# A change to a kernel

A Trainium2 kernel in raw Bass. Each change is traced through the code before it is run; then its result is given, and at the end why.

## The inputs

The reference program's inputs, by name, type and shape:

~~~text
L0_attn_out: float32 [16, 512, 128]
L0_attn_W_write: float32 [128, 128]
L0_attn_W_read: float32 [128, 128]
L0_attn_decay: float32 [2]
L0_attn_log_alpha: float32 [2]
L0_ffn_router_w: float32 [8, 128]
L0_ffn_w1: float32 [8, 256, 128]
L0_ffn_b1: float32 [8, 256]
L0_ffn_w2: float32 [8, 128, 256]
L0_ffn_b2: float32 [8, 128]
L0_c: float32 [16, 128]
L0_wmod: float32 [128, 768]
~~~

## The kernel

This version passes the check below.

~~~python
from contextlib import ExitStack
import concourse.bass as bass
from concourse import mybir
F32 = mybir.dt.float32
F32R = mybir.dt.float32r
U32 = mybir.dt.uint32
ALU = mybir.AluOpType
ACT = mybir.ActivationFunctionType
P = 128
EPS = 1e-5
GATE_FLOOR = 0.25
E_CONST = 2.718281828459045
SA, CA, GA, SB, CB, GB = range(6)
HALVES = 2
class Batch:
    def __init__(self, pair, k=0):
        self.n = pair * 2 + k
        self.par = k % 2
        self.half = pair + k // 2
    def next(self):
        later = Batch(0, 0)
        later.n, later.par, later.half = self.n + 1, 1 - self.par, self.half + self.par
        return later
def wait(engine, semaphore, value):
    if isinstance(value, int) and value <= 0:
        return
    engine.wait_ge(semaphore, value)
def stand_alone(engine, passed):
    engine.sem_inc(passed, 1)
def adaln_retention_moe(nc, x, w_write, w_read, decay, log_alpha, router_w, w1, b1, w2, b2, c, wmod, out):
    B, T, D = x.shape
    H = decay.shape[0]
    DH = D // H
    E, F = b1.shape
    NC = T // P
    NM = 6
    EH = E * HALVES
    assert D == P and F == HALVES * P and T == 512 and H == 2 and EH == 16 and B % 2 == 0
    LAST = (B - 4) // 2
    PIECES = 4
    EP = E // PIECES
    combine_dram = nc.dram_tensor("combine_rows", [2, NC, E, P], F32, kind="Internal").ap()
    with ExitStack() as ctx:
        def sb(name, shape, dt=F32):
            return ctx.enter_context(nc.sbuf_tensor(name, shape, dt))
        def psum(name, shape):
            return ctx.enter_context(nc.psum_tensor(name, shape, F32))
        def sem(name):
            return ctx.enter_context(nc.semaphore(name))
        ident = sb("ident", [P, P])
        ones = sb("ones", [P, P])
        minus_half = sb("minus_half", [P, 4])
        eps_tile = sb("eps_tile", [P, 4])
        zeros = sb("zeros", [P, 4])
        e_base = sb("e_base", [P, 4])
        lag = sb("lag", [P, NC * P])
        steps = sb("steps", [P, 3 * P])
        back = sb("back", [P, 3 * DH])
        expert_ids = sb("expert_ids", [P, NC, E])
        same_head = sb("same_head", [P, 3, P])
        mask = sb("mask", [P, H, NC * P])
        wk_decay = sb("wk_decay", [P, 3, P])
        rk_decay = sb("rk_decay", [P, 3 * P])
        decay_all = sb("decay_all", [P, H])
        decay_row = sb("decay_row", [P, 1])
        alpha_row = sb("alpha_row", [P, 1])
        dtmp = sb("dtmp", [P, 4, 3])
        gelu_warm = sb("gelu_warm", [P, 3])
        loggam = sb("loggam", [P, 3])
        chunk_decay = sb("chunk_decay", [P, 1])
        c_sb = sb("c_sb", [B, P])
        silu_c = sb("silu_c", [B, 4, P])
        silu_ct = sb("silu_ct", [P, B])
        wmod_sb = sb("wmod_sb", [P, NM * P])
        mods = sb("mods", [P, B, NM])
        gate_tmp = sb("gate_tmp", [P, 2, 4, B])
        ww_sb = sb("ww_sb", [P, P])
        wr_sb = sb("wr_sb", [P, P])
        rw_sb = sb("rw_sb", [E, P])
        b1_sb = sb("b1_sb", [EH, P])
        b2_sb = sb("b2_sb", [E, P])
        wwt = sb("wwt", [P, P])
        wrt = sb("wrt", [P, P])
        rwt = sb("rwt", [P, E])
        b1t = sb("b1t", [P, EH])
        b2t = sb("b2t", [P, E])
        w1_raw = sb("w1_raw", [P, EH, P])
        w2_raw = sb("w2_raw", [P, E, F])
        w1_hi = sb("w1_hi", [P, EH, P], F32R)
        w1_lo = sb("w1_lo", [P, EH, P], F32R)
        w2_hi = sb("w2_hi", [P, EH, P], F32R)
        w2_lo = sb("w2_lo", [P, EH, P], F32R)
        cur = sb("cur", [P, 2, NM])
        x_in = sb("x_in", [P, 2, T])
        stats = sb("stats", [P, 2, NC, 6])
        moments = sb("moments", [P, 2, NC, 2])
        var_eps = sb("var_eps", [P, 2, NC])
        rstd = sb("rstd", [P, 2, NC])
        minus_mean = sb("minus_mean", [P, 2, NC])
        xhat = sb("xhat", [P, 2, T])
        h_t = sb("h_t", [P, 1 + T])
        ga_h = sb("ga_h", [P, T])
        v_sb = sb("v_sb", [P, T])
        kept = sb("kept", [P, H, T])
        wk_g = sb("wk_g", [P, 3 * P])
        rk_g = sb("rk_g", [P, 3 * P])
        state = sb("state", [P, 3, P])
        r_t = sb("r_t", [P, T])
        z_t = sb("z_t", [P, T])
        x1 = sb("x1", [P, 2, T])
        h2 = sb("h2", [P, T])
        h2_hi = sb("h2_hi", [P, 2, T], F32R)
        h2_lo = sb("h2_lo", [P, 2, T], F32R)
        logits = sb("logits", [P, NC, E])
        top_val = sb("top_val", [P, NC, 8])
        top_idx = sb("top_idx", [P, NC, 8], U32)
        top_f = sb("top_f", [P, NC, 2])
        gap = sb("gap", [P, NC])
        gap_exp = sb("gap_exp", [P, NC])
        gap_sum = sb("gap_sum", [P, NC])
        probs = sb("probs", [P, 2, NC])
        hot = sb("hot", [P, 2, NC, E])
        combine = sb("combine", [P, NC, E])
        combine_t = sb("combine_t", [NC * E, P])
        combine_all = sb("combine_all", [P, 2, NC, E, P])
        g = sb("g", [P, 4, T])
        g_hi = sb("g_hi", [P, 4, T], F32R)
        g_lo = sb("g_lo", [P, 4, T], F32R)
        y_w = sb("y_w", [P, 2, T])
        y_sum = sb("y_sum", [P, T])
        f_t = sb("f_t", [P, T])
        out_sb = sb("out_sb", [P, 2, T])
        ps_mid = [psum(f"ps_mid{i}", [P, T]) for i in range(2)]
        ps_y = [psum(f"ps_y{i}", [P, T]) for i in range(2)]
        bank0 = psum("bank0", [P, T])
        bank1 = psum("bank1", [P, T])
        bank2 = psum("bank2", [P, T])
        bank3 = psum("bank3", [P, T])
        N_SMALL = 6
        N_DECAY = 1 + 2 * H
        s_small = sem("small_loaded")
        s_c = sem("c_loaded")
        s_decay = sem("decay_loaded")
        w1_loaded = sem("w1_loaded")
        w2_loaded = sem("w2_loaded")
        x_loaded = [sem(f"x_loaded{i}") for i in range(2)]
        s_pool = sem("pool_const")
        s_act = sem("act_const")
        s_dve = sem("dve_const")
        s_dve0 = sem("dve_setup_steps")
        s_turn = sem("small_weights_turned")
        s_mask = sem("masks_ready")
        x_rows = x.rearrange("b (c p) d -> b p c d", p=P)
        out_rows = out.rearrange("b (c p) d -> b p c d", p=P)
        def chunks(ap):
            return ap.rearrange("p (c d) -> p c d", d=P)
        combine_loaded = [[sem(f"combine_loaded{i}_{j}") for j in range(PIECES)] for i in range(2)]
        out_stored = [sem(f"out_stored{i}") for i in range(2)]
        combine_stored = sem("combine_stored")
        xhat_turned = sem("xhat_turned")
        scores_ready = sem("scores_ready")
        wk_turned = sem("wk_turned")
        values_ready = sem("values_ready")
        updates_ready = sem("updates_ready")
        reads_ready = sem("reads_ready")
        mixed_ready = sem("mixed_ready")
        z_turned = sem("z_turned")
        xhat2_turned = sem("xhat2_turned")
        logits_ready = sem("logits_ready")
        combine_turned = sem("combine_turned")
        ffn_turned = sem("ffn_turned")
        weights_turned = sem("weights_turned")
        weights_hi = sem("weights_hi")
        weights_lo = sem("weights_lo")
        mid_ready = sem("mid_ready")
        y_parts = sem("y_parts")
        h_ready = sem("h_ready")
        values_copied = sem("values_copied")
        reads_copied = sem("reads_copied")
        h2_ready = sem("h2_ready")
        h2_hi_ready = sem("h2_hi_ready")
        combine_copied = sem("combine_copied")
        g_ready = sem("g_ready")
        g_hi_ready = sem("g_hi_ready")
        cur_ready = sem("cur_ready")
        ln_stats = [sem(f"ln_stats{i}") for i in range(2)]
        ln_moments = [sem(f"ln_moments{i}") for i in range(2)]
        scores_masked = sem("scores_masked")
        wk_scaled = sem("wk_scaled")
        updates_masked = sem("updates_masked")
        states_ready = sem("states_ready")
        z_ready = sem("z_ready")
        x1_ready = sem("x1_ready")
        h2_lo_ready = sem("h2_lo_ready")
        logits_copied = sem("logits_copied")
        router_step = sem("router_step")
        dve_passed = sem("dve_passed")
        sp_passed = sem("sp_passed")
        gap_ready = sem("gap_ready")
        hot_scaled = sem("hot_scaled")
        combine_ready = sem("combine_ready")
        g_lo_ready = sem("g_lo_ready")
        y_weighted = sem("y_weighted")
        f_scaled = sem("f_scaled")
        out_ready = sem("out_ready")
        eps_added = [sem(f"eps_added{i}") for i in range(2)]
        rstd_ready = [sem(f"rstd_ready{i}") for i in range(2)]
        normalized = [sem(f"normalized{i}") for i in range(2)]
        pool_passed = sem("pool_passed")
        rk_scaled = sem("rk_scaled")
        ga_h_ready = sem("ga_h_ready")
        gap_exp_ready = sem("gap_exp_ready")
        y_added = sem("y_added")
        ROUTER_STEPS = 7
        START = 12
        PREPARE = ({11: (0, 1), 12: (2, 3), 14: (4, 5)}, {0: (6, 7)})
        def first(a):
            return isinstance(a.n, int) and a.n == 0
        def blocks_of(q):
            hi, lo = (w1_hi, w1_lo) if q < 4 else (w2_hi, w2_lo)
            es = slice(4 * (q % 4), 4 * (q % 4) + 4)
            return (ps_mid + ps_y)[q % 4], hi[:, es, :], lo[:, es, :]
        def run_slots(engine, slot):
            slot(None, None, Batch(0, 0), None, PREPARE[0])
            slot(None, Batch(0, 0), Batch(0, 1), None, PREPARE[1])
            slot(Batch(0, 0), Batch(0, 1), Batch(0, 2), None)
            for k in (1, 2):
                slot(Batch(0, k), Batch(0, k + 1), Batch(0, k + 2), Batch(0, k - 1))
            with engine.Fori(1, LAST, 1) as pair:
                for k in (1, 2):
                    slot(Batch(pair, k), Batch(pair, k + 1), Batch(pair, k + 2), Batch(pair, k - 1))
            slot(Batch(LAST, 1), Batch(LAST, 2), Batch(LAST, 3), Batch(LAST, 0))
            slot(Batch(LAST, 2), Batch(LAST, 3), None, Batch(LAST, 1))
            slot(Batch(LAST, 3), None, None, Batch(LAST, 2))
            slot(None, None, None, Batch(LAST, 3))
        with nc.Block() as block:
            @block.sync
            def _(sp):
                sp.dma_start(chunks(x_in[:, 0, :]), x_rows[0]).then_inc(x_loaded[0], 16)
                sp.dma_start(c_sb[:], c).then_inc(s_c, 16)
                sp.dma_start(wmod_sb[:], wmod).then_inc(s_small, 16)
                for dst, src in ((ww_sb, w_write), (wr_sb, w_read), (rw_sb, router_w), (b2_sb, b2)):
                    sp.dma_start(dst[:], src).then_inc(s_small, 16)
                sp.dma_start(b1_sb[:], b1.rearrange("e (a f) -> (e a) f", a=HALVES)).then_inc(s_small, 16)
                sp.dma_start(chunks(x_in[:, 1, :]), x_rows[1]).then_inc(x_loaded[1], 16)
                for q in range(4):
                    es = slice(4 * q, 4 * q + 4)
                    sp.dma_start(w1_raw[:, es, :],
                                 w1.rearrange("e (a f) h -> f (e a) h", a=HALVES)[:, es, :]).then_inc(w1_loaded, 16)
                for q in range(4):
                    es = slice(2 * q, 2 * q + 2)
                    sp.dma_start(w2_raw[:, es, :], w2.rearrange("e h f -> h e f")[:, es, :]).then_inc(w2_loaded, 16)
                def hold(semaphore, value):
                    wait(sp, semaphore, value)
                    stand_alone(sp, sp_passed)
                def load_x(a):
                    hold(x1_ready, a.n - 1)
                    sp.dma_start(chunks(x_in[:, a.par, :]), x_rows[a.n]).then_inc(x_loaded[a.par], 16)
                def store(f):
                    hold(out_ready, f.n + 1)
                    sp.dma_start(out_rows[f.n], chunks(out_sb[:, f.par, :])).then_inc(out_stored[f.par], 16)
                def spread_combine(a):
                    hold(combine_copied, a.n + 1)
                    for j in range(PIECES):
                        hold(combine_loaded[a.par][j], 16 * a.half)
                    sp.dma_start(combine_dram[a.par].rearrange("c e t -> (c e) t"),
                                 combine_t[:]).then_inc(combine_stored, 16)
                    hold(combine_stored, 16 * (a.n + 1))
                    hold(y_weighted, E * (a.n - 1))
                    for j in range(PIECES):
                        es = slice(j * EP, (j + 1) * EP)
                        sp.dma_start(combine_all[:, a.par, :, es, :],
                                     combine_dram[a.par, :, es, :].partition_broadcast(P)).then_inc(
                                         combine_loaded[a.par][j], 16)
                def slot(b, late, early, f, prepare={}):
                    if f is not None:
                        store(f)
                    if isinstance(late, Batch) and early is not None and not (isinstance(early.n, int) and early.n == B - 1):
                        load_x(early.next())
                    if late is not None:
                        spread_combine(late)
                run_slots(sp, slot)
                for i in range(2):
                    sp.wait_ge(out_stored[i], 16 * (B // 2))
            @block.tensor
            def _(pe):
                mm, turn = nc.tensor.matmul, nc.tensor.transpose
                def w1_block(m, k):
                    if k == 0:
                        if isinstance(m.n, int) and m.n == 0:
                            pe.wait_ge(weights_lo, 8)
                        pe.wait_ge(h2_hi_ready, m.n + 1)
                        pe.wait_ge(h2_lo_ready, m.n + 1)
                    wait(pe, g_hi_ready, EH * m.n + k - 1)
                    dst = ps_mid[k % 2][:]
                    mm(dst, w1_hi[:, k, :], h2_hi[:, m.par, :], start=True, stop=False)
                    mm(dst, w1_hi[:, k, :], h2_lo[:, m.par, :], start=False, stop=False)
                    mm(dst, w1_lo[:, k, :], h2_hi[:, m.par, :], start=False, stop=True).then_inc(mid_ready, 1)
                def w2_block(b, k):
                    e = k // 2
                    if k % 2 == 0:
                        wait(pe, y_weighted, E * b.n + e - 1)
                    pe.wait_ge(g_lo_ready, EH * b.n + k + 1)
                    dst = ps_y[e % 2][:]
                    mm(dst, w2_hi[:, k, :], g_hi[:, k % 4, :], start=(k % 2 == 0), stop=False)
                    mm(dst, w2_hi[:, k, :], g_lo[:, k % 4, :], start=False, stop=False)
                    mm(dst, w2_lo[:, k, :], g_hi[:, k % 4, :], start=False, stop=(k % 2 == 1)).then_inc(y_parts, 1)
                def turn_four(dst, src, done):
                    for i in range(NC):
                        last = turn(dst[:, i * P:(i + 1) * P], src[:, i * P:(i + 1) * P], ident[:])
                    last.then_inc(done, 1)
                def turn_xhat(a):
                    pe.wait_ge(normalized[0], a.n + 1)
                    wait(pe, z_ready, a.n)
                    turn_four(bank0, xhat[:, 0, :], xhat_turned)
                def turn_ffn(f, late):
                    pe.wait_ge(f_scaled, f.n + 1)
                    if late is not None:
                        pe.wait_ge(values_copied, late.n + 1)
                    else:
                        pe.wait_ge(logits_copied, B)
                    turn_four(bank1, f_t, ffn_turned)
                def scores(a):
                    pe.wait_ge(h_ready, a.n + 1)
                    wait(pe, h2_hi_ready, a.n)
                    wait(pe, reads_copied, a.n)
                    for i in range(NC):
                        for h in range(H):
                            rows = slice(h * DH, (h + 1) * DH)
                            last = mm([bank2, bank3][h][:, i * P:(i + 1) * P], h_t[rows, i * P:(i + 1) * P],
                                      h_t[rows, i * P + 1:(i + 1) * P + 1], start=True, stop=True)
                    last.then_inc(scores_ready, 1)
                    for i in range(NC - 1):
                        last = turn(bank0[:, i * P:(i + 1) * P], h_t[:, i * P:(i + 1) * P], ident[:])
                    last.then_inc(wk_turned, 1)
                def values(a):
                    wait(pe, logits_copied, a.n)
                    for i in range(NC):
                        last = mm(bank1[:, i * P:(i + 1) * P], h_t[:, i * P + 1:(i + 1) * P + 1], wwt[:],
                                  start=True, stop=True)
                    last.then_inc(values_ready, 1)
                def updates(a):
                    pe.wait_ge(wk_scaled, a.n + 1)
                    pe.wait_ge(values_copied, a.n + 1)
                    pe.wait_ge(scores_masked, a.n + 1)
                    for i in range(NC - 1):
                        last = mm(bank2[:, i * P:(i + 1) * P], wk_g[:, i * P:(i + 1) * P], v_sb[:, i * P:(i + 1) * P],
                                  start=True, stop=True)
                    last.then_inc(updates_ready, 1)
                def reads(a):
                    pe.wait_ge(states_ready, 2 * (a.n + 1))
                    wait(pe, combine_copied, a.n)
                    pe.wait_ge(rk_scaled, a.n + 1)
                    for i in range(NC):
                        cols = slice(i * P, (i + 1) * P)
                        if i:
                            mm(bank3[:, cols], state[:, i - 1, :], rk_g[:, (i - 1) * P:i * P], start=True, stop=False)
                        for h in range(H):
                            last = mm(bank3[h * DH:(h + 1) * DH, cols], v_sb[:, i * P + h * DH:i * P + (h + 1) * DH],
                                      kept[:, h, cols], start=(i == 0), stop=True)
                    last.then_inc(reads_ready, 1)
                def mix(a):
                    pe.wait_ge(reads_copied, a.n + 1)
                    mm(bank0[:], wrt[:], r_t[:], start=True, stop=True).then_inc(mixed_ready, 1)
                def turn_z(a):
                    pe.wait_ge(z_ready, a.n + 1)
                    wait(pe, out_ready, a.n - 1)
                    turn_four(bank1, z_t, z_turned)
                def turn_xhat2(a):
                    pe.wait_ge(normalized[1], a.n + 1)
                    turn_four(bank2, xhat[:, 1, :], xhat2_turned)
                def router(a):
                    pe.wait_ge(h2_ready, a.n + 1)
                    for i in range(NC):
                        last = mm(bank1[:, i * E:(i + 1) * E], h2[:, i * P:(i + 1) * P], rwt[:], start=True, stop=True)
                    last.then_inc(logits_ready, 1)
                def turn_combine(a, early):
                    pe.wait_ge(combine_ready, a.n + 1)
                    if early is not None:
                        pe.wait_ge(scores_masked, early.n + 1)
                    turn(bank3[0:NC * E, 0:P], combine[:].rearrange("p c e -> p (c e)"),
                         ident[:]).then_inc(combine_turned, 1)
                def turn_weights(q):
                    bank, _, _ = blocks_of(q)
                    pe.wait_ge(w1_loaded if q < 4 else w2_loaded, 64)
                    wait(pe, weights_lo, q - 3)
                    for j in range(4):
                        eh = 4 * (q % 4) + j
                        src = w1_raw[:, eh, :] if q < 4 else w2_raw[:, eh // 2, (eh % 2) * P:(eh % 2 + 1) * P]
                        last = turn(bank[:, j * P:(j + 1) * P], src, ident[:])
                    last.then_inc(weights_turned, 1)
                early_parts = {10: turn_xhat, 12: scores, 13: values}
                late_parts = {1: reads, 2: mix, 4: turn_z, 9: turn_xhat2, 11: router}
                def slot(b, late, early, f, prepare={}):
                    for k in range(EH):
                        for q in prepare.get(k, ()):
                            turn_weights(q)
                        if b is not None and k + 2 < EH:
                            w1_block(b, k + 2)
                        elif late is not None and b is not None and k + 2 >= EH:
                            w1_block(late, k + 2 - EH)
                        elif late is not None and b is None and k == START:
                            w1_block(late, 0)
                            w1_block(late, 1)
                        if late is not None and k in late_parts:
                            late_parts[k](late)
                        if early is not None and k in early_parts:
                            early_parts[k](early)
                        if late is not None and k == 14:
                            turn_combine(late, early)
                        if f is not None and k == 3:
                            turn_ffn(f, late)
                        if b is not None:
                            w2_block(b, k)
                        if early is not None and k == 15:
                            updates(early)
                pe.wait_ge(s_pool, 2)
                pe.wait_ge(s_small, 16 * N_SMALL)
                nc.tensor.transpose(bank2[:, 0:P], ww_sb[:], ident[:])
                nc.tensor.transpose(bank2[:, P:2 * P], wr_sb[:], ident[:])
                nc.tensor.transpose(bank2[:, 256:256 + E], rw_sb[:], ident[0:E, 0:E])
                nc.tensor.transpose(bank2[:, 272:272 + EH], b1_sb[:], ident[0:EH, 0:EH])
                nc.tensor.transpose(bank2[:, 288:288 + E], b2_sb[:], ident[0:E, 0:E]).then_inc(s_turn, 1)
                pe.wait_ge(s_dve, 3)
                nc.tensor.transpose(bank3[:, NM * B:(NM + 1) * B], silu_c[:, 3, :], ident[0:B, 0:B]).then_inc(s_turn, 1)
                pe.wait_ge(s_dve, 4)
                for j in range(NM):
                    last = nc.tensor.matmul(bank3[:, j * B:(j + 1) * B], wmod_sb[:, j * P:(j + 1) * P], silu_ct[:],
                                            start=True, stop=True)
                last.then_inc(s_turn, 1)
                run_slots(pe, slot)
            @block.scalar
            def _(act):
                def hidden(m, k):
                    s = EH * m.n + k
                    act.wait_ge(mid_ready, s + 1)
                    wait(act, g_lo_ready, s - 3)
                    nc.scalar.activation(g[:, k % 4, :], ps_mid[k % 2][:], ACT.Gelu,
                                         bias=b1t[:, k:k + 1]).then_inc(g_ready, 1)
                    wait(act, y_parts, s - 3)
                    nc.scalar.activation(g_hi[:, k % 4, :], ps_mid[k % 2][:], ACT.Gelu,
                                         bias=b1t[:, k:k + 1]).then_inc(g_hi_ready, 1)
                def modulated_h(a):
                    act.wait_ge(xhat_turned, a.n + 1)
                    act.wait_ge(cur_ready, a.n + 1)
                    wait(act, values_ready, a.n)
                    wait(act, rk_scaled, a.n)
                    wait(act, ga_h_ready, a.n)
                    nc.scalar.activation(h_t[:, 1:1 + T], bank0[:], ACT.Identity, bias=cur[:, a.par, SA:SA + 1],
                                         scale=cur[:, a.par, CA:CA + 1]).then_inc(h_ready, 1)
                def copy_values(a):
                    act.wait_ge(values_ready, a.n + 1)
                    wait(act, reads_ready, a.n)
                    nc.scalar.activation(v_sb[:], bank1[:], ACT.Copy).then_inc(values_copied, 1)
                def copy_reads(a):
                    act.wait_ge(reads_ready, a.n + 1)
                    wait(act, mixed_ready, a.n)
                    nc.scalar.activation(r_t[:], bank3[:], ACT.Copy).then_inc(reads_copied, 1)
                def modulated_h2(a):
                    act.wait_ge(xhat2_turned, a.n + 1)
                    wait(act, logits_ready, a.n)
                    wait(act, h2_lo_ready, a.n)
                    bias, scale = cur[:, a.par, SB:SB + 1], cur[:, a.par, CB:CB + 1]
                    nc.scalar.activation(h2[:], bank2[:], ACT.Identity, bias=bias, scale=scale).then_inc(h2_ready, 1)
                    wait(act, mid_ready, EH * (a.n - 1))
                    nc.scalar.activation(h2_hi[:, a.par, :], bank2[:], ACT.Identity, bias=bias,
                                         scale=scale).then_inc(h2_hi_ready, 1)
                def copy_combine(a):
                    act.wait_ge(combine_turned, a.n + 1)
                    wait(act, combine_stored, 16 * a.n)
                    nc.scalar.activation(combine_t[:], bank3[0:NC * E, 0:P], ACT.Copy).then_inc(combine_copied, 1)
                def weights_high(q):
                    bank, hi, _ = blocks_of(q)
                    act.wait_ge(weights_turned, q + 1)
                    nc.scalar.activation(hi, chunks(bank[:]), ACT.Copy).then_inc(weights_hi, 1)
                early_parts = {10: modulated_h, 13: copy_values}
                late_parts = {1: copy_reads, 9: modulated_h2, 14: copy_combine}
                def slot(b, late, early, f, prepare={}):
                    for k in range(EH):
                        for q in prepare.get(k, ()):
                            weights_high(q)
                        if b is not None and k + 2 < EH:
                            hidden(b, k + 2)
                        elif late is not None and b is not None and k + 2 >= EH:
                            hidden(late, k + 2 - EH)
                        elif late is not None and b is None and k == START:
                            hidden(late, 0)
                            hidden(late, 1)
                        if late is not None and k in late_parts:
                            late_parts[k](late)
                        if early is not None and k in early_parts:
                            early_parts[k](early)
                act.dma_start(decay_all[:], decay.partition_broadcast(P)).then_inc(s_decay, 16)
                for h in range(H):
                    rows = slice(h * DH, (h + 1) * DH)
                    act.dma_start(decay_row[rows, :], decay[h:h + 1].partition_broadcast(DH)).then_inc(s_decay, 16)
                    act.dma_start(alpha_row[rows, :], log_alpha[h:h + 1].partition_broadcast(DH)).then_inc(s_decay, 16)
                act.wait_ge(s_decay, 16 * N_DECAY)
                nc.scalar.activation(dtmp[:, 0, 0:H], decay_all[:], ACT.Exp, scale=-1.0)
                nc.scalar.activation(dtmp[:, 0, H:H + 1], decay_row[:], ACT.Exp, scale=-1.0)
                nc.scalar.activation(alpha_row[:], alpha_row[:], ACT.Exp).then_inc(s_act, 1)
                act.wait_ge(s_c, 16)
                nc.scalar.activation(silu_c[:, 0, :], c_sb[:], ACT.Exp, scale=-1.0).then_inc(s_act, 1)
                act.wait_ge(s_dve, 1)
                nc.scalar.activation(loggam[:], dtmp[:, 2, :], ACT.Ln).then_inc(s_act, 1)
                act.wait_ge(s_act, 3)
                act.wait_ge(s_dve, 2)
                for h in range(H):
                    nc.scalar.activation(mask[:, h, :], lag[:], ACT.Exp, scale=loggam[:, h:h + 1]).then_inc(s_act, 1)
                act.wait_ge(s_pool, 4)
                for h in range(H):
                    nc.scalar.activation(wk_decay[:, :, h * DH:(h + 1) * DH],
                                         back[:].rearrange("p (a b) -> p a b", a=3), ACT.Exp,
                                         scale=loggam[:, h:h + 1])
                nc.scalar.activation(rk_decay[:], steps[:], ACT.Exp, scale=loggam[:, H:H + 1])
                nc.scalar.activation(chunk_decay[:], loggam[:, H:H + 1], ACT.Exp, scale=float(P)).then_inc(s_act, 1)
                nc.scalar.activation(gelu_warm[:], loggam[:], ACT.Gelu)
                run_slots(act, slot)
            @block.vector
            def _(dve):
                tt, ts, stt = nc.vector.tensor_tensor, nc.vector.tensor_scalar, nc.vector.scalar_tensor_tensor
                def split(m, k):
                    s = EH * m.n + k
                    dve.wait_ge(g_hi_ready, s + 1)
                    wait(dve, y_parts, s - 3)
                    tt(g_lo[:, k % 4, :], g[:, k % 4, :], g_hi[:, k % 4, :].bitcast(F32),
                       ALU.subtract).then_inc(g_lo_ready, 1)
                def weigh(b, e):
                    dve.wait_ge(y_parts, EH * b.n + 2 * e + 2)
                    if e % EP == 0:
                        dve.wait_ge(combine_loaded[b.par][e // EP], 16 * (b.half + 1))
                    wait(dve, y_added, (E - 1) * b.n + {0: -1, 1: 0, 2: 1}.get(e, e - 2))
                    stt(out=chunks(y_w[:, e % 2, :]), in0=chunks(ps_y[e % 2][:]), scalar=b2t[:, e:e + 1],
                        in1=combine_all[:, b.par, :, e, :], op0=ALU.add, op1=ALU.mult).then_inc(y_weighted, 1)
                def statistics(a, which, src):
                    for i in range(NC):
                        last = nc.vector.bn_stats(stats[:, which, i, :], src[:, i * P:(i + 1) * P])
                    last.then_inc(ln_stats[which], 1)
                def aggregate(a, which):
                    dve.wait_ge(ln_stats[which], a.n + 1)
                    wait(dve, normalized[which], a.n)
                    stand_alone(dve, dve_passed)
                    for i in range(NC):
                        last = nc.vector.bn_aggr(moments[:, which, i, :], stats[:, which, i, :])
                    last.then_inc(ln_moments[which], 1)
                def start(a):
                    dve.wait_ge(x_loaded[a.par], 16 * (a.half + 1))
                    statistics(a, 0, x_in[:, a.par, :])
                    aggregate(a, 0)
                def pick_modulation(a):
                    if first(a):
                        modulation()
                    wait(dve, z_ready, a.n - 1)
                    nc.vector.tensor_copy(cur[:, a.par, :], mods[:, a.n, :]).then_inc(cur_ready, 1)
                def mask_scores(a):
                    dve.wait_ge(scores_ready, a.n + 1)
                    if first(a):
                        dve.wait_ge(s_mask, H)
                        dve.wait_ge(s_act, 6)
                    wait(dve, reads_ready, a.n)
                    tt(kept[:, 0, :], bank2[:], mask[:, 0, :], ALU.mult)
                    tt(kept[:, 1, :], bank3[:], mask[:, 1, :], ALU.mult).then_inc(scores_masked, 1)
                def scale_wk(a):
                    dve.wait_ge(wk_turned, a.n + 1)
                    wait(dve, updates_ready, a.n)
                    tt(chunks(wk_g[:]), chunks(bank0[:, 0:3 * P]), wk_decay[:], ALU.mult).then_inc(wk_scaled, 1)
                def states(a):
                    dve.wait_ge(updates_ready, a.n + 1)
                    wait(dve, reads_ready, a.n)
                    tt(state[:], chunks(bank2[:, 0:3 * P]), same_head[:], ALU.mult).then_inc(updates_masked, 1)
                    dve.wait_ge(updates_masked, a.n + 1)
                    for i in (1, 2):
                        stt(out=state[:, i, :], in0=state[:, i - 1, :], scalar=chunk_decay[:], in1=state[:, i, :],
                            op0=ALU.mult, op1=ALU.add).then_inc(states_ready, 1)
                        dve.wait_ge(states_ready, 2 * a.n + i)
                def gate_mixed(a):
                    dve.wait_ge(mixed_ready, a.n + 1)
                    dve.wait_ge(ga_h_ready, a.n + 1)
                    wait(dve, z_turned, a.n)
                    stt(out=z_t[:], in0=bank0[:], scalar=cur[:, a.par, GA:GA + 1], in1=ga_h[:], op0=ALU.mult,
                        op1=ALU.add).then_inc(z_ready, 1)
                def residual(a):
                    dve.wait_ge(z_turned, a.n + 1)
                    tt(x1[:, a.par, :], x_in[:, a.par, :], bank1[:], ALU.add).then_inc(x1_ready, 1)
                    dve.wait_ge(x1_ready, a.n + 1)
                    statistics(a, 1, x1[:, a.par, :])
                def aggregate_x1(a):
                    aggregate(a, 1)
                def route(a):
                    done = ROUTER_STEPS * a.n
                    dve.wait_ge(logits_ready, a.n + 1)
                    nc.vector.tensor_copy(logits[:], bank1[:, 0:NC * E].rearrange("p (c e) -> p c e", e=E)).then_inc(logits_copied, 1)
                    dve.wait_ge(logits_copied, a.n + 1)
                    wait(dve, gap_ready, a.n)
                    stand_alone(dve, dve_passed)
                    for i in range(NC):
                        last = nc.vector.max(top_val[:, i, :], logits[:, i, :])
                    last.then_inc(router_step, 1)
                    dve.wait_ge(router_step, done + 1)
                    wait(dve, gap_exp_ready, a.n)
                    tt(gap[:], top_val[:, :, 1], top_val[:, :, 0], ALU.subtract).then_inc(gap_ready, 1)
                def route_indices(a):
                    done = ROUTER_STEPS * a.n
                    for i in range(NC):
                        last = nc.vector.max_index(top_idx[:, i, :], top_val[:, i, :], logits[:, i, :])
                    last.then_inc(router_step, 1)
                    dve.wait_ge(router_step, done + 2)
                    nc.vector.tensor_copy(top_f[:], top_idx[:, :, 0:2]).then_inc(router_step, 1)
                    dve.wait_ge(router_step, done + 3)
                    for j in range(2):
                        last = tt(hot[:, j, :, :], expert_ids[:], top_f[:, :, j:j + 1].to_broadcast([P, NC, E]), ALU.is_equal)
                    last.then_inc(router_step, 1)
                def route_end(a):
                    done = ROUTER_STEPS * a.n
                    dve.wait_ge(gap_exp_ready, a.n + 1)
                    ts(gap_sum[:], gap_exp[:], 1.0, None, ALU.add).then_inc(router_step, 1)
                    dve.wait_ge(router_step, done + 5)
                    nc.vector.reciprocal(probs[:, 0, :], gap_sum[:]).then_inc(router_step, 1)
                    dve.wait_ge(router_step, done + 6)
                    tt(probs[:, 1, :], probs[:, 0, :], gap_exp[:], ALU.mult).then_inc(router_step, 1)
                    dve.wait_ge(router_step, done + 7)
                    for j in range(2):
                        last = tt(hot[:, j, :, :], hot[:, j, :, :],
                                  probs[:, j, :].unsqueeze(2).to_broadcast([P, NC, E]), ALU.mult)
                    last.then_inc(hot_scaled, 1)
                    dve.wait_ge(hot_scaled, a.n + 1)
                    wait(dve, combine_turned, a.n)
                    tt(combine[:], hot[:, 0, :, :], hot[:, 1, :, :], ALU.add).then_inc(combine_ready, 1)
                def scale_ffn(f):
                    dve.wait_ge(y_added, (E - 1) * (f.n + 1))
                    ts(f_t[:], y_sum[:], mods[:, f.n, GB:GB + 1], None, ALU.mult).then_inc(f_scaled, 1)
                def finish(f):
                    dve.wait_ge(ffn_turned, f.n + 1)
                    wait(dve, out_stored[f.par], 16 * f.half)
                    tt(out_sb[:, f.par, :], x1[:, f.par, :], bank1[:], ALU.add).then_inc(out_ready, 1)
                def modulation():
                    dve.wait_ge(s_turn, 2)
                    nc.vector.tensor_copy(silu_ct[:], bank3[:, NM * B:(NM + 1) * B]).then_inc(s_dve, 1)
                    nc.vector.tensor_copy(wwt[:], bank2[:, 0:P])
                    nc.vector.tensor_scalar(wrt[:], bank2[:, P:2 * P], alpha_row[:], None, ALU.mult)
                    nc.vector.tensor_copy(rwt[:], bank2[:, 256:256 + E])
                    nc.vector.tensor_copy(b1t[:], bank2[:, 272:272 + EH])
                    nc.vector.tensor_copy(b2t[:], bank2[:, 288:288 + E])
                    dve.wait_ge(s_turn, 3)
                    nc.vector.tensor_copy(mods[:].rearrange("p b j -> p j b"),
                                          bank3[:, 0:NM * B].rearrange("p (j b) -> p j b", j=NM)).then_inc(s_dve0, 1)
                    dve.wait_ge(s_dve0, 5)
                    for j in (CA, CB):
                        nc.vector.tensor_scalar(mods[:, :, j], mods[:, :, j], 1.0, None, ALU.add)
                    gates = ((0, GA), (1, GB))
                    for i, j in gates:
                        nc.vector.tensor_scalar(gate_tmp[:, i, 0, :], mods[:, :, j], -1.0, None, ALU.mult)
                        last = nc.vector.tensor_scalar(gate_tmp[:, i, 1, :], mods[:, :, j], 0.0, 2.0, ALU.is_ge, ALU.mult)
                    last.then_inc(s_dve0, 1)
                    dve.wait_ge(s_dve0, 6)
                    for i, j in gates:
                        last = nc.vector.tensor_tensor(gate_tmp[:, i, 2, :], gate_tmp[:, i, 0, :], mods[:, :, j], ALU.max)
                    last.then_inc(s_dve0, 1)
                    dve.wait_ge(s_dve0, 7)
                    for i, j in gates:
                        last = nc.vector.tensor_scalar(gate_tmp[:, i, 3, :], gate_tmp[:, i, 2, :], GATE_FLOOR, None, ALU.max)
                    last.then_inc(s_dve0, 1)
                    dve.wait_ge(s_dve0, 8)
                    for i, j in gates:
                        last = nc.vector.scalar_tensor_tensor(out=mods[:, :, j], in0=gate_tmp[:, i, 1, :], scalar=-1.0,
                                                              in1=gate_tmp[:, i, 3, :], op0=ALU.add, op1=ALU.mult)
                    last.then_inc(s_dve0, 1)
                    dve.wait_ge(s_dve0, 9)
                def weights_low(q):
                    bank, hi, lo = blocks_of(q)
                    dve.wait_ge(weights_hi, q + 1)
                    tt(lo, chunks(bank[:]), hi.bitcast(F32), ALU.subtract).then_inc(weights_lo, 1)
                early_parts = {1: start, 9: pick_modulation, 13: mask_scores, 14: scale_wk, 15: states}
                late_parts = {2: gate_mixed, 4: residual, 5: aggregate_x1, 11: route, 12: route_indices, 13: route_end}
                def slot(b, late, early, f, prepare={}):
                    for k in range(EH):
                        for q in prepare.get(k, ()):
                            weights_low(q)
                        if b is not None and k + 1 < EH:
                            split(b, k + 1)
                        elif late is not None and k + 1 == EH:
                            split(late, 0)
                        if f is not None and k == 0:
                            weigh(f, E - 1)
                        if b is not None and k % 2 == 0 and k:
                            weigh(b, k // 2 - 1)
                        if f is not None and k == 2:
                            scale_ffn(f)
                        if late is not None and k in late_parts:
                            late_parts[k](late)
                        if early is not None and k in early_parts:
                            early_parts[k](early)
                        if f is not None and k == 3:
                            finish(f)
                nc.vector.memset(h_t[:, 0:1], 0.0)
                nc.vector.memset(same_head[:], 0.0).then_inc(s_dve0, 1)
                dve.wait_ge(s_dve0, 1)
                for h in range(H):
                    nc.vector.memset(same_head[h * DH:(h + 1) * DH, :, h * DH:(h + 1) * DH], 1.0)
                dve.wait_ge(s_act, 1)
                nc.vector.tensor_scalar(dtmp[:, 1, :], dtmp[:, 0, :], 1.0, None, ALU.add).then_inc(s_dve0, 1)
                dve.wait_ge(s_dve0, 2)
                nc.vector.reciprocal(dtmp[:, 2, :], dtmp[:, 1, :]).then_inc(s_dve, 1)
                dve.wait_ge(s_pool, 3)
                nc.vector.tensor_scalar(lag[:], lag[:], 0.0, None, ALU.max).then_inc(s_dve, 1)
                dve.wait_ge(s_act, 2)
                nc.vector.tensor_scalar(silu_c[:, 1, :], silu_c[:, 0, :], 1.0, None, ALU.add).then_inc(s_dve0, 1)
                dve.wait_ge(s_dve0, 3)
                nc.vector.reciprocal(silu_c[:, 2, :], silu_c[:, 1, :]).then_inc(s_dve0, 1)
                dve.wait_ge(s_dve0, 4)
                nc.vector.tensor_tensor(silu_c[:, 3, :], silu_c[:, 2, :], c_sb[:], ALU.mult).then_inc(s_dve, 1)
                run_slots(dve, slot)
            @block.gpsimd
            def _(pool):
                def normalize(a, which, src, turned):
                    pool.wait_ge(ln_moments[which], a.n + 1)
                    nc.gpsimd.tensor_tensor(var_eps[:, which, :], moments[:, which, :, 1], eps_tile[:],
                                            ALU.add).then_inc(eps_added[which], 1)
                    pool.wait_ge(eps_added[which], a.n + 1)
                    nc.gpsimd.tensor_tensor(rstd[:, which, :], var_eps[:, which, :], minus_half[:], ALU.pow)
                    wait(pool, turned, a.n)
                    nc.gpsimd.tensor_tensor(minus_mean[:, which, :], zeros[:], moments[:, which, :, 0],
                                            ALU.subtract).then_inc(rstd_ready[which], 1)
                    pool.wait_ge(rstd_ready[which], a.n + 1)
                    stand_alone(pool, pool_passed)
                    for i in range(NC):
                        last = nc.gpsimd.tensor_scalar(xhat[:, which, i * P:(i + 1) * P], src[:, i * P:(i + 1) * P],
                                                       minus_mean[:, which, i:i + 1], rstd[:, which, i:i + 1],
                                                       ALU.add, ALU.mult)
                    last.then_inc(normalized[which], 1)
                def split_h2(a):
                    pool.wait_ge(h2_hi_ready, a.n + 1)
                    wait(pool, mid_ready, EH * (a.n - 1))
                    nc.gpsimd.tensor_tensor(h2_lo[:, a.par, :], h2[:], h2_hi[:, a.par, :].bitcast(F32),
                                            ALU.subtract).then_inc(h2_lo_ready, 1)
                def scale_h(a):
                    pool.wait_ge(h_ready, a.n + 1)
                    if first(a):
                        pool.wait_ge(s_act, 6)
                    wait(pool, reads_ready, a.n)
                    wait(pool, z_ready, a.n)
                    nc.gpsimd.tensor_tensor(rk_g[:], h_t[:, 1 + P:1 + T], rk_decay[:], ALU.mult).then_inc(rk_scaled, 1)
                    nc.gpsimd.tensor_scalar(ga_h[:], h_t[:, 1:1 + T], cur[:, a.par, GA:GA + 1], 0.0, ALU.mult,
                                            ALU.add).then_inc(ga_h_ready, 1)
                def exp_gap(a):
                    pool.wait_ge(gap_ready, a.n + 1)
                    wait(pool, combine_ready, a.n)
                    nc.gpsimd.tensor_tensor(gap_exp[:], e_base[:], gap[:], ALU.pow).then_inc(gap_exp_ready, 1)
                def add_y(b, e):
                    n = (E - 1) * b.n + e
                    pool.wait_ge(y_weighted, E * b.n + e + 1)
                    if e == 1:
                        wait(pool, f_scaled, b.n)
                        nc.gpsimd.tensor_tensor(y_sum[:], y_w[:, 0, :], y_w[:, 1, :], ALU.add).then_inc(y_added, 1)
                    else:
                        pool.wait_ge(y_added, n - 1)
                        nc.gpsimd.tensor_tensor(y_sum[:], y_sum[:], y_w[:, e % 2, :], ALU.add).then_inc(y_added, 1)
                def slot(b, late, early, f, prepare={}):
                    for k in range(EH):
                        if f is not None and k == 0:
                            add_y(f, E - 1)
                        if b is not None and k % 2 == 0 and k >= 4:
                            add_y(b, k // 2 - 1)
                        if early is not None and k == 1:
                            normalize(early, 0, x_in[:, early.par, :], xhat_turned)
                        if late is not None and k == 5:
                            normalize(late, 1, x1[:, late.par, :], xhat2_turned)
                        if late is not None and k == 9:
                            split_h2(late)
                        if late is not None and k == 11:
                            exp_gap(late)
                        if early is not None and k == 11:
                            scale_h(early)
                nc.gpsimd.memset(ones[:], 1.0).then_inc(s_pool, 1)
                nc.gpsimd.memset(minus_half[:], -0.5)
                nc.gpsimd.memset(eps_tile[:], EPS)
                nc.gpsimd.memset(zeros[:], 0.0)
                nc.gpsimd.memset(e_base[:], E_CONST)
                pool.wait_ge(s_pool, 1)
                nc.gpsimd.affine_select(out=ident[:], in_=ones[:], compare_op=ALU.is_equal, fill=0.0, base=0,
                                        pattern=[[-1, P]], channel_multiplier=1).then_inc(s_pool, 1)
                nc.gpsimd.iota(lag[:], pattern=[[0, NC], [1, P]], base=-1, channel_multiplier=-1,
                               allow_small_or_imprecise_dtypes=True).then_inc(s_pool, 1)
                nc.gpsimd.iota(steps[:], pattern=[[0, 3], [1, P]], base=0, channel_multiplier=0,
                               allow_small_or_imprecise_dtypes=True)
                nc.gpsimd.iota(back[:], pattern=[[0, 3 * DH]], base=P - 1, channel_multiplier=-1,
                               allow_small_or_imprecise_dtypes=True)
                nc.gpsimd.iota(expert_ids[:], pattern=[[0, NC], [1, E]], base=0, channel_multiplier=0,
                               allow_small_or_imprecise_dtypes=True).then_inc(s_pool, 1)
                for h in range(H):
                    pool.wait_ge(s_act, 4 + h)
                    nc.gpsimd.affine_select(out=mask[:, h, :], in_=mask[:, h, :], compare_op=ALU.is_gt, fill=0.0,
                                            base=0, pattern=[[0, NC], [1, P]], channel_multiplier=-1).then_inc(s_mask, 1)
                run_slots(pool, slot)
_INS = ["L0_attn_out", "L0_attn_W_write", "L0_attn_W_read", "L0_attn_decay", "L0_attn_log_alpha",
        "L0_ffn_router_w", "L0_ffn_w1", "L0_ffn_b1", "L0_ffn_w2", "L0_ffn_b2", "L0_c", "L0_wmod"]
def kernel(**inputs):
    import numpy as np
    import concourse.bacc as bacc
    from concourse.bass_utils import run_bass_kernel_spmd
    nc = bacc.Bacc("TRN2", target_bir_lowering=False, num_devices=1)
    arrays, args = {}, []
    for name in _INS:
        a = np.ascontiguousarray(inputs[name])
        arrays[f"in_{name}"] = a
        args.append(nc.dram_tensor(f"in_{name}", a.shape, mybir.dt.from_np(a.dtype), kind="ExternalInput").ap())
    shape = inputs["L0_attn_out"].shape
    out = nc.dram_tensor("out_0", shape, F32, kind="ExternalOutput").ap()
    adaln_retention_moe(nc, *args, out)
    r = run_bass_kernel_spmd(nc, [arrays], core_ids=[0])
    return r.results[0]["out_0"]
~~~

## The check

Each version is built for the chip and then run in the instruction-level simulator with its race detector on. The run must end, and the outputs must be finite and agree with the reference within bounds. A version can fail by a data race, a semaphore race, a deadlock, NaN or inf, wrong values, a read of memory that it has not written, or a refusal by the build. The simulator fills memory that was never written with NaN and refuses most reads of bytes that still belong to an earlier tile. The race detector takes semaphore waits and drains, with what follows from them, as order. Queue order serves between TensorE's matmuls and transposes, except in the row-tile case below; on another engine it does not order a compute instruction's write after an earlier compute instruction's read, whatever the distance. It also counts as data races, when nothing orders them, two engines on one PSUM bank and 32-partition quadrant, reads included; two matmuls from different row tiles of one tiling mode into one bank and quadrant; and two Pool instructions in which different Q7 cores both read or both write the same 16 partitions, the cores being counted from each operand's start partition. A wait on an engine's compute instruction covers its earlier compute instructions. Most reads of SBUF or PSUM bytes last written under another tensor's name are refused, padding included.

## Change 1, to the kernel above

~~~diff
--- before.py
+++ after.py
@@ -465,6 +465,9 @@
                     wait(act, mid_ready, EH * (a.n - 1))
                     nc.scalar.activation(h2_hi[:, a.par, :], bank2[:], ACT.Identity, bias=bias,
                                          scale=scale).then_inc(h2_hi_ready, 1)
+                def scale_ffn(f):
+                    act.wait_ge(y_added, (E - 1) * (f.n + 1))
+                    nc.scalar.activation(f_t[:], y_sum[:], ACT.Copy, scale=mods[:, f.n, GB:GB + 1]).then_inc(f_scaled, 1)
                 def copy_combine(a):
                     act.wait_ge(combine_turned, a.n + 1)
                     wait(act, combine_stored, 16 * a.n)
@@ -479,6 +482,8 @@
                     for k in range(EH):
                         for q in prepare.get(k, ()):
                             weights_high(q)
+                        if f is not None and k == 2:
+                            scale_ffn(f)
                         if b is not None and k + 2 < EH:
                             hidden(b, k + 2)
                         elif late is not None and b is not None and k + 2 >= EH:
@@ -546,6 +551,7 @@
                 def start(a):
                     dve.wait_ge(x_loaded[a.par], 16 * (a.half + 1))
                     statistics(a, 0, x_in[:, a.par, :])
+                def aggregate_x(a):
                     aggregate(a, 0)
                 def pick_modulation(a):
                     if first(a):
@@ -582,9 +588,9 @@
                 def residual(a):
                     dve.wait_ge(z_turned, a.n + 1)
                     tt(x1[:, a.par, :], x_in[:, a.par, :], bank1[:], ALU.add).then_inc(x1_ready, 1)
+                def aggregate_x1(a):
                     dve.wait_ge(x1_ready, a.n + 1)
                     statistics(a, 1, x1[:, a.par, :])
-                def aggregate_x1(a):
                     aggregate(a, 1)
                 def route(a):
                     done = ROUTER_STEPS * a.n
@@ -626,9 +632,6 @@
                     dve.wait_ge(hot_scaled, a.n + 1)
                     wait(dve, combine_turned, a.n)
                     tt(combine[:], hot[:, 0, :, :], hot[:, 1, :, :], ALU.add).then_inc(combine_ready, 1)
-                def scale_ffn(f):
-                    dve.wait_ge(y_added, (E - 1) * (f.n + 1))
-                    ts(f_t[:], y_sum[:], mods[:, f.n, GB:GB + 1], None, ALU.mult).then_inc(f_scaled, 1)
                 def finish(f):
                     dve.wait_ge(ffn_turned, f.n + 1)
                     wait(dve, out_stored[f.par], 16 * f.half)
@@ -670,7 +673,7 @@
                     bank, hi, lo = blocks_of(q)
                     dve.wait_ge(weights_hi, q + 1)
                     tt(lo, chunks(bank[:]), hi.bitcast(F32), ALU.subtract).then_inc(weights_lo, 1)
-                early_parts = {1: start, 9: pick_modulation, 13: mask_scores, 14: scale_wk, 15: states}
+                early_parts = {1: start, 3: aggregate_x, 9: pick_modulation, 13: mask_scores, 14: scale_wk, 15: states}
                 late_parts = {2: gate_mixed, 4: residual, 5: aggregate_x1, 11: route, 12: route_indices, 13: route_end}
                 def slot(b, late, early, f, prepare={}):
                     for k in range(EH):
@@ -684,14 +687,12 @@
                             weigh(f, E - 1)
                         if b is not None and k % 2 == 0 and k:
                             weigh(b, k // 2 - 1)
-                        if f is not None and k == 2:
-                            scale_ffn(f)
+                        if f is not None and k == 3:
+                            finish(f)
                         if late is not None and k in late_parts:
                             late_parts[k](late)
                         if early is not None and k in early_parts:
                             early_parts[k](early)
-                        if f is not None and k == 3:
-                            finish(f)
                 nc.vector.memset(h_t[:, 0:1], 0.0)
                 nc.vector.memset(same_head[:], 0.0).then_inc(s_dve0, 1)
                 dve.wait_ge(s_dve0, 1)
@@ -761,7 +762,7 @@
                             add_y(f, E - 1)
                         if b is not None and k % 2 == 0 and k >= 4:
                             add_y(b, k // 2 - 1)
-                        if early is not None and k == 1:
+                        if early is not None and k == 3:
                             normalize(early, 0, x_in[:, early.par, :], xhat_turned)
                         if late is not None and k == 5:
                             normalize(late, 1, x1[:, late.par, :], xhat2_turned)
~~~

### Trace

1. Hunks in order.
 - ACT gains `scale_ffn(f)`: waits `y_added`, reads `y_sum` and `mods[:, f.n, GB:GB+1]`, writes `f_t`, increments `f_scaled`.
 - The ACT slot calls it at k == 2, before `hidden(b, 4)`.
 - DVE `start` loses `aggregate(a, 0)`, which becomes `aggregate_x` at early k = 3.
 - The `x1_ready` wait and `statistics(a, 1, ...)` move from `residual` (k = 4) to `aggregate_x1` (k = 5).
 - DVE `scale_ffn` and its call go, with its `y_added` wait.
 - `finish(f)` at k = 3 moves ahead of the late and early parts.
 - Pool `normalize(early, 0, ...)` moves from k = 1 to k = 3.

2. Operands of the new activation. EH = 16, so E = 8. `y_sum` and `f_t` are SBUF [128,512] F32, and the scale is a [128,1] pointer. The Trainium skill allows scale as a per-partition SBUF pointer for an ACTIVATE, and says copy is in every table set, so no wrong table is met beside Gelu. In the loop `f.n` is a register; DVE used the same indexed pointer, while ACT's earlier pointers (`cur[:, a.par, ...]`) were static. The Trainium skill does not say that a register-held scale address is barred; some build risk remains. The value is `y_sum * gate`, as before.

3. Does ACT see finished `mods`? DVE `modulation` ends with `dve.wait_ge(s_dve0, 9)`, then `pick_modulation` copies to `cur` and increments `cur_ready`. ACT's `modulated_h(0)` waits `cur_ready` 1 in the first slot, long before `scale_ffn(0)`. Ordered.

4. RAW and WAR on `y_sum`. For f = 0 ACT waits `y_added` 7, the last add of batch 0; for f = 5 it waits 42. The next overwrite is `add_y(b, 1)`, which has `wait(pool, f_scaled, b.n)`: for b = 1 it needs 1, which ACT's read of batch 0 now provides. Both directions hold.

5. WAR on `f_t`: can ACT write batch f while PE still transposes f-1? ACT has no wait on `ffn_turned`. Chain for f = 1: `y_added` 14 comes from Pool's `add_y(1, 7)`, which waits `y_weighted` 16, from DVE `weigh(1, 7)` at k = 0. DVE ran `finish(0)` in the slot before, with `dve.wait_ge(ffn_turned, 1)`. So that wait precedes the increment ACT depends on. The last f, B-1, has the same chain.

6. Bank1: `turn_ffn(B-1)` in the last slot overwrites what `finish(B-2)` read. The old `f_scaled` came from DVE after that finish. Now `f_scaled` B comes from ACT, after `y_added` 7B, after DVE `weigh(B-1, 7)`, which follows `finish(B-2)`; a wait on that weigh covers the earlier DVE instruction. With late present, `turn_z` of the previous slot waited on `out_ready`, and `values_copied` covers ACT's read.

7. What did the removed DVE `y_added` wait protect? `weigh(b, 0)` overwrites `y_w[:, 0]` and waits 7b-1, which is `add_y(f, 6)`; `weigh(b, 1)` waits 7b, which is `add_y(f, 7)`. Those are its own waits. Later writes to `hot` are covered by `combine_loaded`, taken in `weigh(b, 0)` at k = 2.

8. Statistics moved apart. `start(a)` writes `stats[:, 0]` after `aggregate_x(a-1)` read it. In between, DVE `mask_scores(a-1)` waits `scores_ready`, behind `h_ready`, `xhat_turned`, `normalized[0]` and so `ln_moments`. For `stats[:, 1]`, `route(a-1)` waits `logits_ready`, likewise behind `normalized[1]`. `aggregate` still waits `ln_stats` and, for `moments`, `normalized`.

9. `x1`: `residual` increments `x1_ready` at k = 4, and `aggregate_x1` waits a.n+1 before `bn_stats`. `finish(f)` reads `x1[f.par]` and residual(f+2) overwrites it one k later on DVE, where queue order would not serve. Residual waits `z_turned`, and PE's `turn_z` waits `out_ready` f+1. Ordered.

10. Pool's `normalize`: `rstd` is rewritten before the `xhat_turned` wait, but `ln_moments` a+1 requires DVE's `normalized` wait, covering the old readers. `x_in` reload waits `x1_ready` of the same batch's residual, after that normalize.

11. Deadlock, middle trip (f, b = f+1). DVE k = 0: `split(b, 1)` needs `hidden(b, 1)` from the prior slot, then `weigh(f, 7)`; Pool k = 0 adds; ACT k = 2 scales, then `hidden(b, 4)`; PE k = 3 turns; DVE k = 3 `split(b, 4)`, `finish`, `aggregate_x`; Pool k = 3 normalizes, then `add_y(b, 1)` at k = 4. PE's `w2_block(b, 3)` needs only `split(b, 3)` from DVE k = 2. No arrow goes backward. The first slot has no f: `start(0)`, `aggregate_x(0)`, normalize, then `turn_xhat` at k = 10. The last slot has only f and runs the same chain.

12. Semaphore increments: `f_scaled` now comes only from ACT, and the others keep a single engine each. The forecast is a pass. The riskiest new access is ACT's write of `f_t` without a direct `ffn_turned` wait, closed by `dve.wait_ge(ffn_turned, f.n + 1)` in `finish` ahead of the next `weigh(f, E - 1)`. The remaining doubt is the register-indexed scale on ACT.

Verdict before the run: it passes the check (chance of passing: 88 in 100).

### Result

The version passed the check.

## Why change 1 passed

A near version deadlocked:

~~~text
DeadlockException: Deadlock detected!
simulate(): machine quiescent with 19 timeline(s) still parked — deadlock:
  Core 0: ACT waits for DVE, DVE waits for ACT.
  The program has branches, so an instruction said to be still to come may never run.
  Core 0: ACT is stuck at I-2292 (EventSemaphore, just before kernel.py:450): cur_ready (Sem149) is 2 and must be >= 3. DVE I-3355 (TensorCopy, kernel.py:563) would add 1, but comes 1 instruction after I-3354, where DVE is stuck; 5 more instructions would add to it.
  Core 0: DVE is stuck at I-3354 (TensorCopy, kernel.py:562): f_scaled (Sem17
~~~

From that version to this one:

~~~diff
--- before.py
+++ after.py
@@ -92,5 +92,4 @@
         w2_lo = sb("w2_lo", [P, EH, P], F32R)
         cur = sb("cur", [P, 2, NM])
-        gate_b = sb("gate_b", [P, 2, 1])
         x_in = sb("x_in", [P, 2, T])
         stats = sb("stats", [P, 2, NC, 6])
@@ -469,5 +468,5 @@
                 def scale_ffn(f):
                     act.wait_ge(y_added, (E - 1) * (f.n + 1))
-                    nc.scalar.activation(f_t[:], y_sum[:], ACT.Copy, scale=gate_b[:, f.par, :]).then_inc(f_scaled, 1)
+                    nc.scalar.activation(f_t[:], y_sum[:], ACT.Copy, scale=mods[:, f.n, GB:GB + 1]).then_inc(f_scaled, 1)
                 def copy_combine(a):
                     act.wait_ge(combine_turned, a.n + 1)
@@ -559,6 +558,4 @@
                         modulation()
                     wait(dve, z_ready, a.n - 1)
-                    wait(dve, f_scaled, a.n - 1)
-                    nc.vector.tensor_copy(gate_b[:, a.par, :], mods[:, a.n, GB:GB + 1])
                     nc.vector.tensor_copy(cur[:, a.par, :], mods[:, a.n, :]).then_inc(cur_ready, 1)
                 def mask_scores(a):
~~~

The easiest place to break it is the gate operand once `scale_ffn` moves to ACT. The version reads `scale=mods[:, f.n, GB:GB + 1]`. `mods` has a column per batch and is written only in `modulation()`, which ends before the first `cur_ready` that ACT awaits, so no gate needs a slot to be freed.

The near version copied the gate into two-slot `gate_b`. `pick_modulation(a)` would overwrite the gate of batch a-2, so it had `wait(dve, f_scaled, a.n - 1)`. But in a slot early is f + 3: by k = 9 ACT has scaled only through a-3, giving a-2 increments. Scaling a-2 comes in the next slot, after ACT's `modulated_h(a)`, which waits `cur_ready` a+1.

It first bites in the third slot, before the loop: a = 2, f is None, DVE needs `f_scaled` 1 and ACT needs `cur_ready` 3. The message shows `cur_ready` 2, with ACT and DVE waiting on each other; the printed text breaks off before the `f_scaled` values, so the 1 is from the code.

The deciding rule: both queues run in order, so a wait may not need an increment that the other engine reaches only behind a wait for an increment that this engine issues behind its own wait; the code gives the two places. `f_t` is kept by `finish`'s `ffn_turned` wait ahead of the next `weigh(f, E - 1)`. How the chip behaves was not run.

The trace in hindsight. The forecast was right. Step 3 decided the gate's visibility: `dve.wait_ge(s_dve0, 9)` precedes the first `cur_ready`, and `mods` is not rewritten per batch. Step 5 closed `f_t`: 14 `y_added` needs 16 `y_weighted`, behind `finish(0)`. Step 11 closed the cycle question; its order recounts correctly, with `split(b, 4)` at DVE k = 3 and `w2_block(b, 3)` needing `split(b, 3)` from k = 2. Step 2 left open whether a register-held scale address is accepted on ACT; the pass settles that for the build and the simulator, not for the chip.

To carry over. When a per-batch operand moves to another engine in a software-pipelined kernel, count the batches between the write and the last use: a two-slot copy whose reuse wait needs a later slot's increment deadlocks when that increment is queued behind a wait for an increment that the copying engine issues only behind that reuse wait, while an operand kept for every batch needs no such wait.
